# A change to a kernel

A Trainium2 kernel in Tile. Each change is traced through the code before it is run; then its result is given, and at the end why.

## The inputs

From the reference program:

~~~python
kernel_name = 'mk_adaln_attn_ffn_d2_seqx_r4_9a46e1'
~~~

The reference program's inputs, by name, type and shape:

~~~text
x: float32 [8, 512, 256]
cond_512: float32 [8, 128]
itok_BxS_0_999: int32 [8, 512]
itok_BxS_0_4: int32 [8, 512]
cond_64: float32 [8, 64]
fside_Bx32_0: float32 [8, 32]
mask_BxS_ik0: int32 [8, 512]
L0_cond_k_aff_w: float32 [256, 128]
L0_cond_k_aff_b: float32 [256]
L0_cond_k_w: float32 [256, 256]
L0_cond_k_b: float32 [256]
L0_cond_o_aff_w: float32 [256, 128]
L0_cond_o_aff_b: float32 [256]
L0_cond_o_w: float32 [256, 256]
L0_cond_o_b: float32 [256]
L0_attn_w_qkv: float32 [768, 256]
L0_attn_b_qkv: float32 [768]
L0_attn_w1_write: float32 [64, 256]
L0_attn_w2_write: float32 [64, 256]
L0_attn_w1_read: float32 [64, 256]
L0_attn_w2_read: float32 [64, 256]
L0_attn_w_out: float32 [256, 256]
L0_attn_b_out: float32 [256]
L0_attn_decay_logits: float32 [16]
L0_attn_bias_scale: float32 [16]
L0_cond2_pw_g: float32 [250, 256]
L0_cond2_pw_b: float32 [250, 256]
L0_cond2_cp_g: float32 [5, 256]
L0_cond2_cp_b: float32 [5, 256]
L0_cond2_tm_g: float32 [5, 256]
L0_cond2_tm_b: float32 [5, 256]
L0_cond2_ms_g: float32 [3, 256]
L0_cond2_ms_b: float32 [3, 256]
L0_cond2_mem_W1: float32 [128, 256]
L0_cond2_mem_b1: float32 [256]
L0_cond2_mem_W2: float32 [256, 256]
L0_cond2_mem_b2: float32 [256]
L0_cond2_mem_g: float32 [256]
L0_cond2_mem_be: float32 [256]
L0_cond2_noi_W1: float32 [64, 256]
L0_cond2_noi_b1: float32 [256]
L0_cond2_noi_W2: float32 [256, 256]
L0_cond2_noi_b2: float32 [256]
L0_cond2_noi_g: float32 [256]
L0_cond2_noi_be: float32 [256]
L0_cond2_res_W1: float32 [32, 256]
L0_cond2_res_b1: float32 [256]
L0_cond2_res_W2: float32 [256, 256]
L0_cond2_res_b2: float32 [256]
L0_cond2_res_g: float32 [256]
L0_cond2_res_be: float32 [256]
L0_cond2_int_W1: float32 [1536, 256]
L0_cond2_int_b1: float32 [256]
L0_cond2_int_W2: float32 [256, 256]
L0_cond2_int_b2: float32 [256]
L0_cond2_int_g: float32 [256]
L0_cond2_int_be: float32 [256]
L0_cond2_aw: float32 [6]
L0_ffn_Wr: float32 [256, 8]
L0_ffn_br: float32 [8]
L0_ffn_W1: float32 [8, 256, 1024]
L0_ffn_b1: float32 [8, 1024]
L0_ffn_W2: float32 [8, 1024, 256]
L0_ffn_b2: float32 [8, 256]
L1_cond_down_project: float32 [256, 64]
L1_cond_down_gamma: float32 [128, 64]
L1_cond_down_beta: float32 [128, 64]
L1_cond_up_project: float32 [64, 256]
L1_cond_up_gamma: float32 [128, 256]
L1_cond_up_beta: float32 [128, 256]
L1_attn_Wq: float32 [256, 256]
L1_attn_bq: float32 [256]
L1_attn_Wk: float32 [256, 256]
L1_attn_bk: float32 [256]
L1_attn_Wv: float32 [256, 256]
L1_attn_bv: float32 [256]
L1_attn_Wo: float32 [256, 256]
L1_attn_bo: float32 [256]
L1_attn_orf: float32 [64, 16]
L1_cond2_W_dec: float32 [128, 7710]
L1_cond2_b_dec: float32 [7710]
L1_cond2_V: float32 [30, 256]
L1_ffn_weight_q: int8 [256, 256]
L1_ffn_weight_scale: float32 [256]
L1_ffn_bias: float32 [256]
~~~

## The kernel

This version passes the check below. Parts that the changes do not touch are left out, as marked.

~~~python
import itertools
from contextlib import ExitStack
import numpy as np
import concourse.bass as bass
import concourse.tile as tile
from concourse import mybir
from concourse._compat import with_exitstack
from concourse.masks import make_identity
F32 = mybir.dt.float32
BF16 = mybir.dt.bfloat16
I32 = mybir.dt.int32
I8 = mybir.dt.int8
# ... lines 13 to 15 left out
P = 128
NB = 8
S = 512
NT = 4
D = 256
H = 16
# ... lines 22 to 33 left out
def tile_kernel(ctx: ExitStack, tc: tile.TileContext, t, out):
# ... lines 35 to 37 left out
    def pool(ctx, name, bufs=1, side="left", space=None):
        kw = {} if space is None else dict(space=space)
        return ctx.enter_context(tc.tile_pool(name=name, bufs=bufs, side=side, reuse_waits="tile", **kw))
    PSUM = bass.MemoryType.PSUM
    pinned = [None]
    def pin(ins):
        if pinned[0] is not None:
            tc.add_manual_dep(ins.ins, pinned[0].ins.name,
                              mybir.DependencyInfo(mybir.DependencyClass.NoSync,
                                                   mybir.DependencyReason.DATA),
                              reason="order of products")
# ... lines 49 to 61 left out
    def load(pool, name, shape, view=None, dt=F32):
        w = pool.tile(shape, dt, tag="w_" + name, name="w_" + name)
        nc.sync.dma_start(out=w, in_=t[name] if view is None else view)
# ... lines 65 to 84 left out
    def stage_a1(ctx):
        cp = pool(ctx, "a1c")
        wk = pool(ctx, "a1w", 2)
        xp = pool(ctx, "a1x", 1, "right")
        ps_mm = pool(ctx, "a1mm", 2, space=PSUM)
        ps_qk = pool(ctx, "a1qk", 4, space=PSUM)
# ... lines 91 to 98 left out
        kaff = load(xp, "ck_affT", [P, D])
        kaffb = load(xp, "ck_affb", [P, 2])
        kwT = load(xp, "ck_wT", [P, 2, D], rows(t["ck_wT"], 2))
        kb = load(xp, "ck_b", [P, 2])
        xT0 = load_xT(0)
        oaff = load(xp, "co_affT", [P, D])
        oaffb = load(xp, "co_affb", [P, 2])
        owT = load(xp, "co_wT", [P, 2, D], rows(t["co_wT"], 2))
        ob = load(xp, "co_b", [P, 2])
        dlp = load(xp, "dlp", [P, 4])
        bsp = load(xp, "bsp", [P, 4])
# ... lines 110 to 112 left out
        def style(nm, aff, affb, wT):
            st = xp.tile([P, 2, NB], F32, tag="st_" + nm, name="st_" + nm)
# ... lines 115 to 119 left out
            yield st
# ... lines 121 to 126 left out
            for oc in range(2):
                for c in range(2):
                    nc.tensor.matmul(ps[:, oc * NB:(oc + 1) * NB], w2[:, c, oc * P:(oc + 1) * P], st2[:, c],
# ... lines 130 to 132 left out
            yield dm
# ... lines 134 to 144 left out
        NU, NSL = 2, 8
# ... lines 146 to 149 left out
        rawv = raw.rearrange("p h (g t) -> p g h t", t=4)
        e5 = xp.tile([P, 2], F32, tag="e5", name="e5")
        nc.vector.tensor_reduce(e5[:, 0:1], eq[:, 0:4], AX.X, ALU.add)
        nc.vector.tensor_reduce(e5[:, 1:2], eq[:, 8:8 + NSL], AX.X, ALU.add)
        othL = xp.tile([P, 32, 4], BF16, tag="othL", name="othL")
        othR = xp.tile([P, P, 4], BF16, tag="othR", name="othR")
        nc.vector.tensor_scalar(othL, eq[:, 0:4].unsqueeze(1).to_broadcast([P, 32, 4]), e5[:, 0:1], 1e30,
                                ALU.subtract, ALU.mult)
        nc.vector.tensor_copy(othR, eq[:, 0:4].unsqueeze(1).to_broadcast([P, P, 4]))
        othLf = othL.rearrange("p n t -> p (n t)")
        othRf = othR.rearrange("p n t -> p (n t)")
        both = xp.tile([P, 16, 4], BF16, tag="both", name="both")
        nc.vector.tensor_scalar(both, othL[:, 0:16], e5[:, 1:2], None, ALU.add)
        bothf = both.rearrange("p n t -> p (n t)")
        pick = xp.tile([P, NSL, 64], BF16, tag="pick", name="pick")
        nc.vector.tensor_tensor(pick, othRf.rearrange("p (s q) -> p s q", q=64),
                                eq[:, 8:8 + NSL].unsqueeze(2).to_broadcast([P, NSL, 64]), ALU.add)
        nmk = xp.tile([P, NT, 32], BF16, tag="nmk", name="nmk")
        nc.vector.memset(nmk, 0.0)
        nc.vector.memset(nmk[:, :, 0:4], 1.0)
        identb = cp.tile([P, P], BF16, tag="identb", name="identb")
        nc.vector.tensor_copy(identb, ident)
        g16 = [slice(32 * j, 32 * j + 16) for j in range(NT)]
        g32 = [slice(32 * j, 32 * j + 32) for j in range(NT)]
        h64 = [slice(64 * a, 64 * a + 64) for a in range(2)]
        ys = []
        for i in range(2):
            y = xp.tile([P, 2, 1 + S], F32, tag=f"y{i}", name=f"y{i}")
            nc.vector.memset(y[:, :, 0:1], 0.0)
            ys.append(y)
# ... lines 180 to 186 stand in the diff
                self.wm = scaled(b, "wm", kwT, st_k) if b else wm0
            def keys(self, oc):
                b = self.b
                if oc == 0:
                    self.kxF = xp.tile([P, 2, S], F32, tag="big", bufs=2, name=f"kxF{b}")
                ps = mm("kx_ps")
                for c in range(2):
                    pmm(ps, self.wm[:, c, oc * P:(oc + 1) * P], self.xT[:, c], start=c == 0, stop=c == 1)
                nc.scalar.activation(self.kxF[:, oc], ps, AF.Identity, bias=kb[:, oc:oc + 1], scale=dmk[:, oc, b:b + 1])
                if oc == 1:
                    kxd = dr.tile([D, S], F32, tag="kxd", name=f"kxd{b}")
                    ond = self.ond = dr.tile([D, S], F32, tag="ond", name=f"ond{b}")
                    nc.sync.dma_start(out=rows(kxd, 2), in_=self.kxF)
                    self.kxv = kxd.rearrange("(h d) s -> d h s", d=DH)
                    self.onv = ond.rearrange("(h d) s -> d h s", d=DH)
            def raws(self, u):
                for j in range(NT):
                    lo = j * P + u * 64
                    nc.sync.dma_start(out=raw[g16[j]], in_=self.kxv[:, :, lo:lo + 64])
            def spread(self, u):
                T = self.T[u] = xp.tile([P, 2 * NSL, 64], F32, tag="T", bufs=2, name="T")
                Tb = self.Tb[u] = xp.tile([P, 2 * NSL, 64], BF16, tag="Tb", bufs=1, name="Tb")
                nc.scalar.copy(T.rearrange("p g (h t) -> p g h t", t=4), rawv)
                nc.gpsimd.tensor_copy(Tb, T)
            def turned(self, u):
                T = self.T[u]
                Vt = self.Vt[u] = xp.tile([P, NSL, P], F32, tag="Vt", bufs=2, name="Vt")
                for half in range(2):
                    ps = mm("Vt_ps")
# ... lines 216 to 239 stand in the diff
                MT = xp.tile([P, P], BF16, tag="MT", bufs=2, name="MT")
                nc.scalar.copy(MT, pst)
                C = self.C[u] = []
                for a in range(2):
# ... lines 244 to 256 stand in the diff
                if a == 0:
                    self.on = xp.tile([P, H * 64], F32, tag="on", bufs=1, name="on").rearrange("p (h n) -> p h n", h=H)
                on, Vt, E = self.on, self.Vt[u], self.E
                ps = mm("ko_ps")
                for sl in range(NSL):
                    for j in range(NT):
                        pmm(ps[g32[j], sl * 64:(sl + 1) * 64], Vt[h64[a], sl, g32[j]],
                            E[j][h64[a], sl * 64:(sl + 1) * 64], start=sl == 0, stop=sl == NSL - 1)
                z = xp.tile([P, S], F32, tag="z", bufs=1, name="z")
                nc.vector.transpose(z, ps)
                zv = z.rearrange("p (n x) -> p n x", x=32)
                rz = xp.tile([P, 16], F32, tag="rz", bufs=2, name="rz")
                nc.vector.reciprocal(rz, zv[:, :, 16])
                nc.vector.tensor_tensor(zv[:, :, 0:DH], zv[:, :, 0:DH],
                                        rz.unsqueeze(2).to_broadcast([P, 16, DH]), ALU.mult)
                z2 = xp.tile([P, S], F32, tag="z2", bufs=1, name="z2")
                nc.vector.transpose(z2, z)
                nc.gpsimd.tensor_copy(on.rearrange("p h (s a t) -> p s a h t", a=2, t=4)[:, :, a],
                                      z2.rearrange("p (s h t) -> p s h t", s=NSL, t=4))
                if a == 1:
                    for j in range(NT):
                        lo = j * P + u * 64
                        nc.sync.dma_start(out=self.onv[:, :, lo:lo + 64], in_=on[g16[j]])
            def back(self):
                b = self.b
                self.oT = xp.tile([P, 2, S], F32, tag="big", bufs=2, name=f"oT{b}")
                nc.sync.dma_start(out=self.oT, in_=rows(self.ond, 2))
                self.wo = scaled(b, "wo", owT, st_o)
            def result(self, oc):
                b = self.b
                ps = mm("y_ps")
                for c in range(2):
# ... lines 289 to 295 stand in the diff
                conds[b] = Cond(b)
            return conds[b]
        c0, c1 = cond(0), cond(1)
        c0.load()
        c0.keys(0)
        c0.keys(1)
        c0.raws(0)
        c1.load()
        c1.keys(0)
        c1.keys(1)
        wB = load(xp, "wvl", [P, 2, 512], rows(t["wvl"], 2))
        bv = bc(cp, "bv", D)
        wqp = load(xp, "wqp", [P, 2, 512], rows(t["wqp"], 2))
        wkp = load(xp, "wkp", [P, 2, 512], rows(t["wkp"], 2))
        bqp = load(xp, "bqp", [P, 4])
        bkp = load(xp, "bkp", [P, 4])
        bout = bc(cp, "bout", D)
        wout = load(cp, "wout", [P, 2, D], rows(t["wout"], 2))
        for i, nm in enumerate(("pid", "cid", "mid")):
            nc.sync.dma_start(out=ids[:, i], in_=t[nm])
        nc.vector.tensor_scalar(ids[:, 1], ids[:, 1], NMS, None, ALU.mult)
        nc.vector.tensor_tensor(ids[:, 1], ids[:, 1], ids[:, 2], ALU.add)
        nc.vector.tensor_scalar(bqp, bqp, DH ** -0.5, None, ALU.mult)
        def ln_sigmoid(name, l, n):
            o = cp.tile([P, n], F32, tag=name, name=name)
            sp = wk.tile([P, H], F32, tag="sp", name="sp")[:, :n]
            nc.scalar.activation(sp, l, AF.Abs)
            nc.scalar.activation(sp, sp, AF.Exp, scale=-1.0)
            nc.scalar.activation(sp, sp, AF.Ln, bias=1.0)
# ... lines 325 to 345 left out
        ramps = xp.tile([P, NT * 2 * H, 6], F32, tag="L", name="ramps", bufs=1).rearrange("p n e -> p (n e)")
# ... lines 347 to 355 left out
        def decays():
# ... lines 357 to 364 left out
            yield
            for h in range(H):
                nc.scalar.activation(wt[:, h], dif, AF.Exp, scale=lnd[:, h:h + 1])
                if h == 7:
                    yield
            nc.gpsimd.affine_select(wt, wt, pattern=[[0, H], [1, P]], compare_op=ALU.is_gt,
                                    fill=0.0, base=0, channel_multiplier=-1)
            yield
        lines = []
        for i in range(2):
            sl = xp.tile([P, NT, 4, 32], F32, tag=f"ln{i}", name=f"ln{i}")
            nc.gpsimd.memset(sl, 0.0)
            lines.append(sl)
        vones = []
        for i in range(2):
# ... lines 380 to 382 left out
            vones.append(v1)
        above = cp.tile([P, NT * P], BF16, tag="above", name="above")
# ... lines 385 to 391 left out
        for i in range(2):
            nm = cp.tile([P, NT, 4, 32], BF16, tag=f"nm{i}", name=f"nm{i}")
            nc.gpsimd.memset(nm, 0.0)
            nmaxs.append(nm)
        maxs = []
        for i in range(2):
            mx = cp.tile([P, 4, 16], F32, tag=f"mx{i}", name=f"mx{i}")
            nc.gpsimd.memset(mx, -3e38)
            maxs.append(mx)
        def points(b):
            y = ys[b % 2]
            v1 = vones[b % 2]
            pts = xp.tile([P, 2, NT * 2 * H, 4], F32, tag="big", bufs=2, name="pts")
            for j in range(NT):
                lo = 1 + j * P
                psb = mm("vl_ps")
                for c in range(2):
                    pmm(psb[:, :448], y[:, c, lo:lo + P], wB[:, c, :448], start=c == 0, stop=c == 1)
                for c in range(2):
                    pmm(psb[:, 448:], y[:, c, lo - 1:lo - 1 + P], wB[:, c, 448:], start=c == 0, stop=c == 1)
                nc.vector.tensor_tensor(v1[:, j, :, 0:DH],
                                        psb[:, :D].rearrange("p (h d) -> p h d", d=DH),
                                        bv.rearrange("p (h d) -> p h d", d=DH), ALU.add)
                nc.scalar.copy(pts[:, :, j * 2 * H:(j + 1) * 2 * H],
                               psb[:, D:].rearrange("p (a h d) -> p a h d", a=2, d=4))
                if j < NT - 1:
                    yield
            p2, p1 = pts[:, 0], pts[:, 1]
            NL = NT * 2 * H
            L = xp.tile([P, NL, 6], F32, tag="L", name="L", bufs=1)
            M = xp.tile([P, H * 64], F32, tag="on", name="M", bufs=1)[:, :NL * 6].rearrange("p (n e) -> p n e", e=6)
            def products(eng, o, u, v, part):
                if part == 0:
                    eng.tensor_tensor(o[:, :, 0:3], u[:, :, 0:1].to_broadcast([P, NL, 3]), v[:, :, 1:4], ALU.mult)
# ... lines 426 to 437 stand in the diff
            nrm = xp.tile([P, NL], F32, tag="nrm", name="nrm", bufs=1)
            nc.vector.tensor_reduce(nrm, M, AX.X, ALU.add)
            yield
            nc.scalar.activation(nrm, nrm, AF.Sqrt)
            nc.vector.tensor_scalar(nrm, nrm, 1e-12, None, ALU.max)
            nc.vector.reciprocal(nrm, nrm)
            units[b] = L.rearrange("p (t h) e -> p t h e", t=NT), nrm.rearrange("p (t h) -> p t h", t=NT)
            yield
        def tables(b, g):
            y = ys[b % 2]
            L, nrm = units[b]
            new = lambda nm, n=S: wk.tile([P, n], F32, tag=nm, name=nm, bufs=3)
            qt0, qts, ktc, kts, kt1 = tabs[b, g] = \
                new("qt0"), new("qts"), new("ktc"), new("kts"), new("kt1", P)
            gs = slice(g * P, (g + 1) * P)
            for w, q in ((wqp, True), (wkp, False)):
                sl = lines[0 if q else 1]
                hs = slice((0 if q else H) + g * 4, (0 if q else H) + g * 4 + 4)
                for j in range(NT):
                    l6 = L[:, j, hs]
                    nc.gpsimd.tensor_tensor(sl[:, j, :, 16:22], l6 if q else rev6(l6),
                                            nrm[:, j, hs].unsqueeze(2).to_broadcast([P, 4, 6]), ALU.mult)
                ps = mm("qt_ps" if q else "kt_ps")
                for c in range(2):
                    pmm(ps, w[:, c, gs], y[:, c, 1:1 + S], start=c == 0, stop=False)
                for j in range(NT):
                    pmm(ps[:, j * P:(j + 1) * P], sl[:, j].rearrange("p h e -> p (h e)"), ident,
                        start=False, stop=j == NT - 1)
                if q:
                    nc.scalar.activation(qt0, ps, AF.Identity, bias=bqp[:, g:g + 1], scale=sq[:, g:g + 1])
                    for dst, src, n in ((0, 1, 2), (3, 3, 1)):
                        nc.gpsimd.tensor_tensor(
                            qts[:, dst * P:(dst + n) * P].rearrange("p (j q) -> p j q", q=P),
                            qt0[:, src * P:(src + n) * P].rearrange("p (j q) -> p j q", q=P),
                            fq[:, g].unsqueeze(1).to_broadcast([P, n, P]), ALU.mult)
                    nc.scalar.activation(qts[:, 2 * P:3 * P], qts[:, 3 * P:], AF.Copy, scale=far[:, g:g + 1])
                else:
                    nc.vector.scalar_tensor_tensor(
                        kts.rearrange("p (j k) -> p j k", k=P), ps.rearrange("p (j k) -> p j k", k=P),
                        bkp[:, g:g + 1], fk[:, g].unsqueeze(1).to_broadcast([P, NT, P]), ALU.add, ALU.mult)
                    nc.scalar.activation(ktc, ps, AF.Copy, scale=isline)
                    nc.scalar.activation(kt1, kts[:, 0:P], AF.Copy, scale=far[:, g:g + 1])
                yield
        class RowShift:
            def __init__(self, hg, tabs):
# ... lines 483 to 487 left out
                self.mx = maxs[hg % 2]
                self.nm = nmaxs[hg % 2]
            def first(self, gs):
                q, k, mx = self.q, self.k, self.mx
                r16 = {g: slice(32 * g, 32 * g + 16) for g in gs}
                tl = lambda j: slice(j * P, (j + 1) * P)
                bank = lambda nm: {g: ps_qk.tile([P, S], F32, tag="qk", name=nm) for g in gs}
# ... lines 495 to 500 left out
                for g in gs:
                    nc.vector.tensor_reduce(mx[:, g, 0:4], d[g].rearrange("p (j k) -> p j k", k=P), AX.X, ALU.max)
# ... lines 503 to 505 left out
                for g in gs:
                    nc.vector.tensor_reduce(mx[:, g, 7:8], o[g][:, :3 * P], AX.X, ALU.max)
            def second(self, gs):
                q, k, mx = self.q, self.k, self.mx
                r16 = {g: slice(32 * g, 32 * g + 16) for g in gs}
                tl = lambda j: slice(j * P, (j + 1) * P)
                o = {g: ps_qk.tile([P, S], F32, tag="qk", name="mx_m") for g in gs}
                for g in gs:
                    pmm(o[g][:, 0:P], q[r16[g], tl(1)], k[r16[g], 0:P], start=True, stop=False)
                for g in gs:
                    pmm(o[g][:, P:3 * P], q[r16[g], tl(2)], k[r16[g], 0:2 * P], start=False, stop=True)
                for g in gs:
                    nc.vector.tensor_reduce(mx[:, g, 5:14:4],
                                            o[g][:, :3 * P].rearrange("p (j k) -> p j k", k=P), AX.X, ALU.max)
            def done(self):
                nm, mx = self.nm, self.mx
                nc.vector.tensor_tensor(mx[:, :, 6], mx[:, :, 9], mx[:, :, 13], ALU.max)
                nc.vector.tensor_tensor(mx[:, :, 0:4], mx[:, :, 0:4], mx[:, :, 4:8], ALU.max)
                nc.vector.tensor_scalar(nm[:, :, :, 0], mx[:, :, 0:4].rearrange("p g j -> p j g"), -1.0, None,
                                        ALU.mult)
                ps = ps_mm.tile([P, S], BF16, tag="mm", name="nm_t")
                for j in range(NT):
                    ptr(ps[:, j * P:(j + 1) * P], nm[:, j].rearrange("p g e -> p (g e)"), identb)
                mt = wk.tile([P, S], BF16, tag="mt", name="mt")
                nc.scalar.copy(mt, ps)
                return mt
# ... lines 532 to 539 left out
        class Heads:
            def __init__(self, b, hg, tabs, AO, mt):
                self.b, self.hg, self.tabs, self.AO, self.mt = b, hg, tabs, AO, mt
# ... lines 543 to 554 left out
            def scores(self, gs):
                qt0, qts, ktc, kts, kt1 = self.tabs
                kw = dict(skip_group_check=True, start=False)
                return [[((self.d[g], onesb[r32[g]], self.mt[r32[g]]), dict(stop=False, **kw)) for g in gs]] + \
                    [[((self.d[g][:, tl(k)], kts[r16[g], tl(k)], qt0[r16[g], tl(k)]), dict(stop=k == 3, **kw))
                      for g in gs] for k in range(NT)]
            def weights(self, gs):
                for g in gs:
                    e = self.ed[g] = wk.tile([P, NT, P], F32, tag="ed", name="ed", bufs=6)
                    nc.scalar.activation(e.rearrange("p k q -> p (k q)"), self.d.pop(g), AF.Exp)
                    zeroed.append(nc.gpsimd.affine_select(
                        e, e, pattern=[[0, NT], [1, P]], compare_op=ALU.is_ge, fill=0.0, base=0,
                        channel_multiplier=-1))
            def left(self, gs, part):
                qt0, qts, ktc, kts, kt1 = self.tabs
                mt = self.mt
                o = self.o = {g: ps_qk.tile([P, S], F32, tag="qk", name=f"o{part}") for g in gs}
                if part == 0:
                    return [
                        [((o[g][:, 0:3 * P], onesb[r32[g]], mt[r32[g], P:]), dict(start=True, stop=False)) for g in gs],
                        [((o[g][:, 0:P], kts[r32[g], 0:P], qts[r32[g], 0:P]), dict(start=False, stop=False)) for g in gs],
                        [((o[g][:, P:3 * P], kt1[r32[g], :], qts[r32[g], P:3 * P]), dict(start=False, stop=True)) for g in gs]]
                return [
                    [((o[g][:, 0:2 * P], onesb[r32[g]], mt[r32[g], 2 * P:]), dict(start=True, stop=False)) for g in gs],
                    [((o[g][:, 2 * P:3 * P], onesb[r32[g]], mt[r32[g], 3 * P:]), dict(start=False, stop=False)) for g in gs],
                    [((o[g][:, 0:2 * P], kts[r32[g], P:2 * P], qts[r32[g], P:3 * P]), dict(start=False, stop=False)) for g in gs],
                    [((o[g][:, 2 * P:3 * P], kts[r32[g], 2 * P:3 * P], qts[r32[g], 3 * P:]), dict(start=False, stop=True)) for g in gs]]
            def left_weights(self, gs, part):
                for g in gs:
                    e = self.eo[g, part] = wk.tile([P, 3 * P], F32, tag="eo", name="eo", bufs=10)
                    nc.scalar.activation(e, self.o[g][:, :3 * P], AF.Exp)
            def values(self):
                v1 = vones[self.b % 2]
                av = ps_qk.tile([P, S], F32, tag="qk", name="av")
# ... lines 589 to 613 left out
            xr = wk.tile([P, NT, D], F32, tag="xr", name=f"xr{b}", bufs=1)
# ... lines 615 to 618 left out
        def finish(b, AO, xr):
# ... lines 620 to 625 left out
            yield
            for j in range(NT):
# ... lines 628 to 631 left out
                if j == 1:
                    yield
            stored.append(nc.sync.dma_start(out=rows(x1d[b], NT), in_=xr))
            yield
        def states():
# ... lines 637 to 642 left out
            w1 = xp.tile([P, 4, D], F32, tag="Vt", name="mw1", bufs=2)
            vec = [raw.rearrange("p h n -> p (h n)")[:NB].rearrange("p (i f) -> p i f", f=D),
                   xp.tile([P, 4, D], F32, tag="on", bufs=1, name="mvec")[:NB],
                   xp.tile([P, 4, D], F32, tag="T", bufs=2, name="mvec")[:NB]]
# ... lines 647 to 651 left out
            for u, (nm, k, src) in enumerate(zip(names, rows_in, ("sT", "c64T", "fsT"))):
# ... lines 653 to 656 left out
                w2.append(w)
                for i, q in enumerate(("_b2", "_g", "_be")):
                    nc.sync.dma_start(out=vec[u][:, i], in_=t[nm + q].partition_broadcast(NB))
            iwa = xp.tile([P, 4, D], F32, tag="T", bufs=2, name="iwa")
            iwb = xp.tile([P, 4, D], F32, tag="Vt", bufs=2, name="iwb")
            nc.sync.dma_start(out=iwa, in_=rows(t["int_W1"], 12)[:, 4:8])
            nc.sync.dma_start(out=iwb[:, 0:2], in_=rows(t["int_W1"], 12)[:, 8:10])
            for _ in range(6):
                yield
# ... lines 666 to 677 left out
            yield
# ... lines 679 to 687 left out
            yield
# ... lines 689 to 695 left out
            yield
            stat = layernorm_stats(wk, [vec[u][:, 0] for u in range(3)], NB)
            for u in range(3):
                nc.vector.tensor_scalar(vec[u][:, 0], vec[u][:, 0], *stat[u], ALU.subtract, ALU.mult)
                nc.vector.tensor_tensor(vec[u][:, 0], vec[u][:, 0], vec[u][:, 1], ALU.mult)
                nc.vector.tensor_tensor(vec[u][:, 0], vec[u][:, 0], vec[u][:, 2], ALU.add)
            yield
            yield
            ps = mm("mt_ps")
            for q in range(6):
                ptr(ps[:, q * NB:(q + 1) * NB], vec[q // 2][:, 0, (q % 2) * P:(q % 2 + 1) * P], ident[:NB, :NB])
            nc.vector.tensor_copy(vT.rearrange("p q b -> p (q b)"), ps[:, :6 * NB])
            yield
            ps = mm("bi_ps")
            for fc in range(2):
                for q in range(6):
                    w = (iwa[:, q] if q < 4 else iwb[:, q - 4])
                    pmm(ps[:, fc * NB:(fc + 1) * NB], w[:, fc * P:(fc + 1) * P], vT[:, q], start=q == 0, stop=q == 5)
            for fc in range(2):
                nc.vector.tensor_scalar(biasT[:, fc], ps[:, fc * NB:(fc + 1) * NB], ib1[:, fc:fc + 1], None, ALU.add)
            yield
        A, B = (0, 1), (2, 3)
        units, tabs = {}, {}
        steps = [(b, g) for b in range(NB) for g in range(4)]
        def take(gen, n=1):
            for _ in range(n):
                next(gen, None)
        order = [(c0, 0), (c0, 1), (c1, 0), (c1, 1)]
        decay = decays()
        point = points(0)
        def front(k):
            c, u = order[k]
# ... lines 728 to 771 stand in the diff
        point = end = none
        def places(b, g):
# ... lines 774 to 780 stand in the diff
            of_n = lambda name, *a: (lambda: getattr(n, name)(*a))
            of_m = lambda name, *a: (lambda: getattr(m, name)(*a))
            of_y = lambda name, *a: (lambda: getattr(y, name)(*a))
            pt = lambda: take(point)
# ... lines 785 to 827 stand in the diff
            if g == 0:
                AO = wk.tile([P, NT, D], F32, tag="AO", name=f"AO{b}")
                point = points(b + 1) if b + 1 < NB else none
            h = Heads(b, g, tabs.pop((b, g)), AO, mt)
            if g == 3:
                h.xr = residual(b)
            table = tables(*steps[i + 2]) if i + 2 < len(steps) else none
            shift = RowShift((g + 1) % 4, tabs[steps[i + 1]]) if i + 1 < len(steps) else None
            due = places(b, g)
            def place(k):
                for call in due[k]:
                    call()
            together(h.incidence(A), last.left(B, 0) if last else ())
# ... lines 841 to 879 stand in the diff
            last.left_weights(B, part)
        last.values()
        last.gather()
        take(end, 9)
        take(finish(last.b, last.AO, last.xr), 9)
        take(state, 99)
    with ExitStack() as sub:
        stage_a1(sub)
    glob = pool(ctx, "glob2", 1, "right")
    xres = glob.tile([P, NTILE, D], F32, tag="xres", name="xres")
    def load_x(b):
        nc.sync.dma_start(out=xres[:, b * NT:(b + 1) * NT], in_=rows(x1d[b], NT))
    gates = glob.tile([P, 2, NTILE], F32, tag="gates", name="gates")
    yrow = glob.tile([P, 2, NTILE], I32, tag="yrow", name="yrow")
    ysc = [dram.tile([NE * CAP, D], F32, tag=f"ysc{b}", name=f"ysc{b}") for b in range(NB)]
    usc = dram.tile([NB, KF, D + 1], F32, tag="usc", name="usc")
    moe = ctx.enter_context(ExitStack())
    mp2 = pool(moe, "moe2")
    bufT = mp2.tile([P, 2, NE, NB, CAP], F32, tag="bufT", name="bufT")
    lg = mp2.tile([P, NTILE, NE], F32, tag="lg", name="lg")
    top = mp2.tile([P, 2, NTILE], F32, tag="top", name="top")
    keep = mp2.tile([P, 2, NTILE], F32, tag="keep", name="keep")
    def stage_a2(ctx):
        gp = pool(ctx, "a2g", 4, "right")
        up = pool(ctx, "a2u", 2, "right")
        cp = pool(ctx, "a2c")
        wk = pool(ctx, "a2w", 2)
        ps_t = pool(ctx, "a2t", 3, space=PSUM)
        ps_h = pool(ctx, "a2h", 1, space=PSUM)
        ps_o = pool(ctx, "a2o", 2, space=PSUM)
        ps_d = pool(ctx, "a2d", 2, space=PSUM)
        NU = NTILE // 2
        U2 = range(2)
        got = {}
        def gather(u):
            got[u] = [[gp.tile([P, w, D], F32, tag=f"g{k}", name=f"g{k}_{n}") for k, w in enumerate((2, 6))]
                      for n in (2 * u, 2 * u + 1)]
            for k, nm in enumerate(("tab_pw", "tab_cm")):
                for i in U2:
                    n = 2 * u + i
                    yield nc.gpsimd.indirect_dma_start(
# ... lines 921 to 923 left out
        for ins, after in zip(itertools.chain(gather(0), gather(1)), zeroed[-9:-1]):
            tc.add_manual_dep(ins.ins, after.ins.name,
                              mybir.DependencyInfo(mybir.DependencyClass.NoSync, mybir.DependencyReason.DATA),
                              reason="order of gathers")
# ... lines 928 to 933 left out
        iw2 = load(cp, "int_W2", [P, 2, D], rows(t["int_W2"], 2))
# ... lines 935 to 937 left out
        wr = load(cp, "Wr", [P, 2, NE], rows(t["Wr"], 2))
# ... lines 939 to 958 left out
        slot = cp.tile([P, NS], F32, tag="slot", name="slot")
        nc.gpsimd.iota(slot, pattern=[[1, NS]], base=1, channel_multiplier=0,
                       allow_small_or_imprecise_dtypes=True)
# ... lines 962 to 971 left out
        cats, hids, xcs, xh_, hh_, ss_, tt_, xct_, sels, hots = ({} for _ in range(10))
        def turn(u, i):
# ... lines 974 to 976 left out
            js = slice(i * P, (i + 1) * P)
            for h, pair in enumerate(((xres[:, n], ss_.pop(n)), (hh_.pop(n), tt_.pop(n)))):
# ... lines 979 to 981 left out
                nc.scalar.copy(cats[u][:, 4 * h:4 * h + 4, js], ps)
# ... lines 983 to 1014 left out
        def choose(b):
            G = [P, NT, NE]
# ... lines 1017 to 1032 left out
            M = new("M", G)
            nc.vector.tensor_tensor(M, oh[:, 0], oh[:, 1], ALU.add)
            sels[b] = oh, e, M
        def places(b):
            oh, e, M = sels[b]
# ... lines 1038 to 1040 left out
            pmm(pf, tri, M.rearrange("p j e -> p (j e)"), start=True, stop=False)
            for j in range(NT - 1):
                n = NT - 1 - j
                pmm(pf[:, (j + 1) * NE:].rearrange("p (j e) -> p j e", e=NE), ones,
                    M[:, j].unsqueeze(1).to_broadcast([P, n, NE]), start=False, stop=j == NT - 2)
# ... lines 1046 to 1059 left out
        def one_hot(b, js):
            sd = sels[b]
            for j in js:
# ... lines 1063 to 1113 left out
        for it in range(1, NU + 7):
            ok = lambda d: it - d if 0 <= it - d < NU else None
            u, v, w, y, z = (ok(d) for d in range(5))
            if u is not None and u < LEAD:
                u = None
            ahead = gather(it + 1) if LEAD <= it + 1 < NU else None
            if u is None and ahead:
                for _ in ahead:
                    pass
            mv = up.tile([P, 4, 2], F32, tag="mv", name="mv", bufs=4)
            if u is not None:
                bn(mv, [xres[:, 2 * u + i] for i in U2], 0)
            if v is not None:
                turn(v, 0)
            if y is not None:
# ... lines 1129 to 1133 left out
            lo, hi = (0 if u is not None else 2), (4 if y is not None else 2)
            if lo < hi:
                rs = inverse(mv, lo, hi)
            if u is not None:
                normalize((u,), rs, negated_means(mv, rs, 2), ahead)
            if w is not None:
                layer1(w, 0)
            if y is not None:
# ... lines 1142 to 1145 left out
            if u is not None:
                mv2, rs2 = pathway((u,))
            if z is not None:
                logits_turn(z)
            if v is not None:
# ... lines 1151 to 1156 left out
            if w is not None:
                layer1(w, 1)
                silu(w)
            if u is not None:
                compartment((u,), mv2, rs2)
            if z is not None:
# ... lines 1163 to 1171 left out
        G = [P, NTILE, NE]
# ... lines 1173 to 1186 left out
    def fetch(b, i):
# ... lines 1188 to 1190 left out
        yq[n, k] = cr.tile([P, D], F32, tag=f"yg{i}", name=f"yg{i}_{b}", bufs=2 if i < 4 else 1)
# ... lines 1192 to 1198 left out
    def load_c():
        dgb = load(cr, "dgb", [P, 128])
        ugb = load(cr, "ugb", [P, 512])
        dp = load(cr, "dp", [P, 2, 64], rows(t["dp"], 2))
        up = load(cr, "up", [64, D])
        wq = load(cr, "WqT", [P, 2, D], rows(t["WqT"], 2))
        wk_ = load(cr, "WkT", [P, 2, D], rows(t["WkT"], 2))
        wv = load(cr, "WvT", [P, 2, D], rows(t["WvT"], 2))
        wo = load(cr, "WoT", [P, 2, D], rows(t["WoT"], 2))
        bq = load(cr, "bq", [P, 2])
        bk = load(cr, "bk", [P, 2])
# ... lines 1210 to 1217 left out
    def stage_b(ctx):
# ... lines 1219 to 1233 left out
        b1 = load(wp, "b1", [P, NE, 8])
# ... lines 1235 to 1283 left out
    def stage_c(ctx):
# ... lines 1285 to 1295 left out
        V = load(cp, "V", [KF, D])
        wq8 = load(cp, "wq8", [P, 2, D // 4], rows(t["wq8"], 2), dt=I32).bitcast(I8)
# ... lines 1298 to 1317 left out
        for i in range(2):
            kv = cp.tile([P, 2, 2, 4, 32], F32, tag=f"kv{i}", name=f"kv{i}")
            nc.gpsimd.memset(kv, 0.0)
            kvs.append(kv)
            vts.append(cp.tile([P, NT, D], F32, tag=f"cv{i}", name=f"cv{i}"))
# ... lines 1323 to 1330 left out
        def combine(b, js=range(NT)):
            for n in (b * NT + j for j in js):
# ... lines 1333 to 1335 left out
        class Front:
# ... lines 1337 to 1371 left out
            def project(self, nm):
                w, bias = (wq, bq) if nm == "q" else (wk_, bk)
                u = wk.tile([P, 2, S], F32, tag=nm + "T", name=nm + "T")
# ... lines 1375 to 1386 left out
            def values(self, js):
                v1 = vts[self.b % 2]
                for j in js:
# ... lines 1390 to 1393 left out
            def kfeatures(self, c):
# ... lines 1395 to 1398 left out
                for j in range(NT):
                    js = slice(j * P, (j + 1) * P)
                    for r in range(4):
                        pmm(ps[r][:, js], kT[R4[r], c, js], bdf[R4[r]], start=j == 0, stop=False)
                    for r in range(4):
                        pmm(ps[r][:, js], kT2[R4[r], c, js], bnf[R4[r]], start=False, stop=j == 3)
# ... lines 1405 to 1436 left out
            def keyvalues_turned(self):
# ... lines 1438 to 1441 left out
                pt = ps.rearrange("p (u e) -> p u e", e=32)
                kvf = kv.rearrange("p u c r e -> p (u c r) e")
                nc.vector.tensor_copy(kvf[0:64, :, 0:16], pt[0:64, :, 0:16])
                nc.scalar.copy(kvf[64:128, :, 16:32], pt[64:128, :, 16:32])
# ... lines 1446 to 1451 left out
                at = self.at = wk.tile([P, 2, S], F32, tag="at", name="at")
# ... lines 1453 to 1467 left out
            def out(self, js):
                for j in js:
                    n = self.b * NT + j
                    ps = small("wo_ps")
                    for c in range(2):
                        pmm(ps[:, :D], self.at[:, c, j * P:(j + 1) * P], wo[:, c], start=c == 0, stop=c == 1)
                    nc.vector.tensor_tensor(xres[:, n], xres[:, n], ps[:, :D], ALU.add)
# ... lines 1475 to 1587 left out
def pack(i):
    f = lambda a: np.ascontiguousarray(a)
    col = lambda a: f(a.reshape(-1, P).T)
# ... lines 1591 to 1593 left out
    d["x"], d["xT"] = f(x), f(x.T)
    d["sT"] = f(i["cond_512"].T)
    p = "L0_cond_"
    d["ck_affT"], d["ck_affb"] = f(i[p + "k_aff_w"].T), col(i[p + "k_aff_b"])
    d["ck_wT"], d["ck_b"] = f(i[p + "k_w"].T), col(i[p + "k_b"])
    d["co_affT"], d["co_affb"] = f(i[p + "o_aff_w"].T), col(i[p + "o_aff_b"])
    d["co_wT"], d["co_b"] = f(i[p + "o_w"].T), col(i[p + "o_b"])
# ... lines 1601 to 1606 left out
    d["wqp"], d["wkp"] = slots(w[:D].T), slots(w[D:2 * D].T)
# ... lines 1608 to 1611 left out
    d["wvl"] = f(np.concatenate([w[2 * D:], i[p + "w2_read"], i[p + "w2_write"],
                                 i[p + "w1_read"], i[p + "w1_write"]], 0).T)
    d["bv"] = f(b[2 * D:])
    d["wout"], d["bout"] = f(i[p + "w_out"].T), i[p + "b_out"]
    d["dl"] = i[p + "decay_logits"]
    ids = lambda a: f(a.reshape(-1, P).T)
    d["pid"], d["cid"], d["mid"] = ids(i["itok_BxS_0_999"]), ids(i["itok_BxS_0_4"]), ids(i["mask_BxS_ik0"])
    d["c64T"], d["fsT"] = f(i["cond_64"].T), f(i["fside_Bx32_0"].T)
# ... lines 1620 to 1640 left out
    for q in "qkvo":
        d[f"W{q}T"] = f(i[p + "W" + q].T)
    d["bq"], d["bk"] = col(i[p + "bq"]), col(i[p + "bk"])
    d["bv1"], d["bo"] = i[p + "bv"], i[p + "bo"]
    d["orfT"] = f(i[p + "orf"].T)
    p = "L1_cond2_"
    d["W_dec"] = f(i[p + "W_dec"].reshape(P, D + 1, KF).transpose(0, 2, 1))
    d["b_dec"] = f(i[p + "b_dec"].reshape(D + 1, KF).T)
    d["V"] = i[p + "V"]
    p = "L1_ffn_"
    d["wq8"] = f(i[p + "weight_q"].T).view(np.int32)
# ... lines 1652 to 1667 left out
~~~

## The check

Each version is built for the chip and then run in the instruction-level simulator with its race detector on. The run must end, and the outputs must be finite and agree with the reference within bounds. A version can fail by a data race, a semaphore race, a deadlock, NaN or inf, wrong values, a read of memory that it has not written, or a refusal by the build. The simulator fills memory that was never written with NaN and refuses most reads of bytes that still belong to an earlier tile. Tile gives a tile its slot at its first write; tiles of one tag take their slots in the order in which the code first writes them, while other ready work may be reordered; a deadlock over slots is found when the kernel is built.

## Change 1, to the kernel above

~~~diff
--- before.py
+++ after.py
@@ -180,7 +180,7 @@
         class Cond:
             def __init__(self, b):
                 self.b = b
-                self.T, self.Tb, self.Vt, self.mx, self.C, self.E = {}, {}, {}, {}, {}, {}
+                self.T, self.Tb, self.Vt, self.C, self.E = {}, {}, {}, {}, {}
             def load(self):
                 b = self.b
                 self.xT = load_xT(b) if b else xT0
@@ -216,24 +216,21 @@
                     for i in range(4):
                         ptr(ps[:, i * P:(i + 1) * P], T[:, (half * 4 + i) * 2:(half * 4 + i) * 2 + 2].rearrange("p g r -> p (g r)"), ident)
                     nc.scalar.copy(Vt[:, half * 4:half * 4 + 4].rearrange("p s e -> p (s e)"), ps)
-            def gram(self, ps, M, js):
+            def gram(self, ps, M):
                 for sl in range(NSL):
                     for a in range(2):
-                        for j in js:
+                        for j in range(NT):
                             m = M[g16[j], 2 * sl + a]
                             pmm(ps[j][h64[a], sl * 64:(sl + 1) * 64], m, m, start=False, stop=sl == NSL - 1)
-            def largest(self, u, js):
-                if js[0] == 0:
-                    self.mx[u] = xp.tile([P, NT, NSL], F32, tag="kmx", bufs=2, name="kmx")
-                mx = self.mx[u]
-                ps = {j: ps_qk.tile([P, S], F32, tag="qk", name="ks_b") for j in js}
-                for j in js:
+            def largest(self, u):
+                mx = xp.tile([P, NT, NSL], F32, tag="kmx", bufs=2, name="kmx")
+                ps = [ps_qk.tile([P, S], F32, tag="qk", name="ks_b") for j in range(NT)]
+                for j in range(NT):
                     pmm(ps[j], othLf[g32[j]], othRf[g32[j]], start=True, stop=False)
-                self.gram(ps, self.Tb[u], js)
-                for j in js:
+                self.gram(ps, self.Tb[u])
+                for j in range(NT):
                     nc.vector.tensor_reduce(mx[:, j], ps[j].rearrange("p (s q) -> p s q", q=64), AX.X, ALU.max)
-                if js[0] == 2:
-                    nc.vector.tensor_scalar(nmk[:, :, 8:8 + NSL], mx, -1.0, None, ALU.mult)
+                nc.vector.tensor_scalar(nmk[:, :, 8:8 + NSL], mx, -1.0, None, ALU.mult)
             def shift(self, u):
                 pst = ps_mm.tile([P, S], BF16, tag="mm", name="nmk_t")[:, :P]
                 ptr(pst, nmk.rearrange("p j e -> p (j e)"), identb)
@@ -244,13 +241,13 @@
                     c = xp.tile([P, NSL, 64], BF16, tag=f"C{a}", bufs=1, name=f"C{a}")
                     nc.gpsimd.tensor_tensor(c, pick, MT[:, h64[a]].unsqueeze(1).to_broadcast([P, NSL, 64]), ALU.mult)
                     C.append(c.rearrange("p s q -> p (s q)"))
-            def weights(self, u, js):
-                ps = {j: ps_qk.tile([P, S], F32, tag="qk", name="ks_f") for j in js}
+            def weights(self, u):
+                ps = [ps_qk.tile([P, S], F32, tag="qk", name="ks_f") for j in range(NT)]
                 for a in range(2):
-                    for j in js:
+                    for j in range(NT):
                         pmm(ps[j][h64[a]], bothf[g32[j]], self.C[u][a][g32[j]], start=True, stop=False)
-                self.gram(ps, self.T[u], js)
-                for j in js:
+                self.gram(ps, self.T[u])
+                for j in range(NT):
                     self.E[j] = xp.tile([P, S], F32, tag="kE", bufs=4, name="kE")
                     self.latest = nc.scalar.activation(self.E[j], ps[j], AF.Exp, scale=DH ** -0.5)
             def out(self, u, a):
@@ -289,7 +286,6 @@
                     pmm(ps, self.wo[:, c, oc * P:(oc + 1) * P], self.oT[:, c], start=c == 0, stop=c == 1)
                 nc.vector.tensor_scalar(ys[b % 2][:, oc, 1:1 + S], ps, dmo[:, oc, b:b + 1],
                                         ob[:, oc:oc + 1], ALU.mult, ALU.add)
-        L, R = (0, 1), (2, 3)
         conds = {}
         def cond(b):
             if b not in conds:
@@ -426,12 +422,10 @@
                 else:
                     eng.tensor_tensor(o[:, :, 3:5], u[:, :, 1:2].to_broadcast([P, NL, 2]), v[:, :, 2:4], ALU.mult)
                     eng.tensor_tensor(o[:, :, 5:6], u[:, :, 2:3], v[:, :, 3:4], ALU.mult)
-            for part in range(2):
-                products(nc.gpsimd, L, p1, p2, part)
-            products(nc.vector, M, p2, p1, 0)
-            yield
-            products(nc.vector, M, p2, p1, 1)
-            yield
+            for o, u, v in ((L, p1, p2), (M, p2, p1)):
+                for part in range(2):
+                    products(nc.gpsimd, o, u, v, part)
+                yield
             nc.vector.tensor_tensor(L, L, M, ALU.subtract)
             nc.gpsimd.tensor_tensor(M, L, L, ALU.mult)
             yield
@@ -728,44 +722,42 @@
             c.spread(u)
             if k + 1 < len(order):
                 order[k + 1][0].raws(order[k + 1][1])
-            c.largest(u, L)
-            c.largest(u, R)
+            c.largest(u)
             c.turned(u)
         front(0)
         c0.shift(0)
-        for k in range(4):
+        for k in range(3):
             c, u = order[k]
-            if k + 1 < 4:
-                front(k + 1)
-            c.weights(u, L)
-            if k == 3:
-                take(point)
-            c.weights(u, R)
+            front(k + 1)
+            c.weights(u)
             with tc.issue_after(c.latest.ins):
                 take(decay)
-            if k + 1 < 4:
-                order[k + 1][0].shift(order[k + 1][1])
-            if k == 3:
-                take(point)
+            order[k + 1][0].shift(order[k + 1][1])
             c.out(u, 0)
-            if k == 3:
-                take(point)
             c.out(u, 1)
             if k == 1:
                 c0.back()
-            if k == 2:
-                c0.result(0)
-                c0.result(1)
-        take(point, 99)
+        c1.weights(1)
+        for oc in range(2):
+            c0.result(oc)
+        take(point, 2)
+        c1.out(1, 0)
+        take(point)
+        c1.out(1, 1)
+        take(point)
         cond(2).load()
         cond(2).keys(0)
-        for st_ in steps[:2]:
-            take(tables(*st_), 99)
+        cond(2).keys(1)
+        cond(2).raws(0)
+        take(point, 99)
+        take(tables(*steps[0]), 99)
         state = states()
         shift = RowShift(0, tabs[steps[0]])
+        table = tables(*steps[1])
         for gs in (A, B):
             shift.first(gs)
             shift.second(gs)
+            take(table)
         mt = shift.done()
         none = iter(())
         last = done = None
@@ -774,7 +766,7 @@
             n = cond(b + 2) if b + 2 < NB else None
             m = cond(b + 3) if b + 3 < NB else None
             y = cond(b + 1) if b + 1 < NB else None
-            out = [[] for _ in range(6)]
+            out = [[] for _ in range(9)]
             def put(k, of, *calls):
                 if of is not None:
                     out[k].extend(calls)
@@ -785,43 +777,41 @@
             fin = lambda: take(end)
             st = lambda: take(state)
             if g == 0:
-                put(0, n, of_n("keys", 1), of_n("raws", 0))
                 put(0, y, of_y("back"))
-                put(2, y, of_y("result", 0))
-                put(3, y, of_y("result", 1))
-                put(4, y, pt)
+                put(3, y, of_y("result", 0))
+                put(4, y, of_y("result", 1))
                 put(5, y, pt)
-                put(5, n, of_n("spread", 0), of_n("raws", 1))
+                put(6, n, of_n("spread", 0), of_n("raws", 1))
+                put(8, y, pt)
             elif g == 1:
-                put(0, y, pt)
-                out[0].append(fin)
-                put(1, y, pt)
-                put(2, n, of_n("largest", 0, L), of_n("turned", 0))
                 put(2, y, pt)
-                put(3, n, of_n("largest", 0, R))
                 put(3, y, pt)
                 out[4].append(fin)
                 put(4, y, pt)
-                put(5, n, of_n("shift", 0), of_n("spread", 1))
                 out[5].append(fin)
                 put(5, y, pt)
+                put(6, y, pt)
+                put(7, n, of_n("largest", 0))
+                out[8].append(fin)
+                put(8, y, pt)
             elif g == 2:
-                put(0, n, of_n("weights", 0, L))
-                put(1, n, of_n("weights", 0, R))
-                put(2, n, of_n("out", 0, 0))
-                put(3, n, of_n("out", 0, 1), of_n("largest", 1, L))
-                put(4, n, of_n("largest", 1, R))
-                put(5, n, of_n("turned", 1))
+                put(0, n, of_n("shift", 0))
+                put(1, n, of_n("weights", 0))
+                put(2, n, of_n("turned", 0), of_n("spread", 1))
+                put(4, n, of_n("out", 0, 0))
+                put(5, n, of_n("out", 0, 1))
+                put(6, m, of_m("load"))
+                put(7, n, of_n("largest", 1))
+                put(8, m, of_m("keys", 0))
             else:
                 put(0, n, of_n("shift", 1))
-                put(1, n, of_n("weights", 1, L))
-                put(2, n, of_n("weights", 1, R))
-                put(3, n, of_n("out", 1, 0))
-                put(4, n, of_n("out", 1, 1))
-                put(4, m, of_m("load"))
-                put(5, m, of_m("keys", 0))
-            if n is None:
-                for k in range(6):
+                put(1, n, of_n("weights", 1))
+                put(2, n, of_n("turned", 1))
+                put(4, n, of_n("out", 1, 0))
+                put(5, n, of_n("out", 1, 1))
+                put(8, m, of_m("keys", 1), of_m("raws", 0))
+            if n is None and (y is None or g > 1):
+                for k in (2, 3, 4, 5, 8):
                     out[k].append(st)
             return out
         for i, (b, g) in enumerate(steps):
@@ -841,39 +831,40 @@
             h.decay(A)
             if last:
                 last.left_weights(B, 0)
-            take(table)
+            place(0)
+            take(table, 2)
+            place(1)
+            place(2)
             if shift:
                 shift.first(A)
-            place(0)
             together(h.scores(A), last.left(B, 1) if last else ())
             if last:
                 last.left_weights(B, 1)
             h.weights(A)
             if shift:
                 shift.second(A)
-            place(1)
+            place(3)
             if last:
                 last.values()
             if shift:
                 shift.first(B)
-            place(2)
+            place(4)
+            if shift:
+                shift.second(B)
             together(h.incidence(B), h.left(A, 0))
             h.decay(B)
             h.left_weights(A, 0)
-            if shift:
-                shift.second(B)
-            take(table)
+            place(5)
+            mt = shift.done() if shift else None
             together(h.scores(B), h.left(A, 1))
             h.left_weights(A, 1)
             h.weights(B)
-            mt = shift.done() if shift else None
-            place(3)
             if last:
                 last.gather()
                 if last.hg == 3:
                     end = finish(last.b, last.AO, last.xr)
-            place(4)
-            place(5)
+            for k in range(6, 9):
+                place(k)
             last = h
         for part in range(2):
             together(last.left(B, part))
~~~

### Trace

1. The diff, hunk by hunk.
- `Cond.__init__` drops `self.mx`. `gram`, `largest` and `weights` lose `js` and run `range(NT)`, so `largest` and `weights` each open four `qk` banks instead of two. `kmx` becomes local.
- `L, R` is removed.
- `points`: M's products move from `nc.vector` to `nc.gpsimd`.
- Prologue: three loop trips plus an unrolled fourth, `decay` taken three times not four, `cond(2).keys(1)` and `raws(0)` moved here, and `tables(*steps[1])` split over the two `RowShift` halves.
- `places`: nine lists, redistributed; states start only for `g > 1` at b=6.
- Main loop: the second `take(table)` joins the first before `last.left(B, 1)`, as `take(table, 2)`; `shift.second(B)` and `shift.done()` move earlier.

2. Names first. `c.largest(u)`, `c.weights(u)` and the `put` tuples `("largest", 0)`, `("weights", 1)` match the new signatures. `ps` is now a list, indexed by j. `L` in `points` and `tables` is local. `out` has 9 lists; `put` uses at most 8; places 0 to 5 are called inline and 6 to 8 in the loop, once each.

3. New operands. M's products read `pts` and write a view of the `on` tile, all SBUF. Of the memories, the Trainium skill's GPSIMD page bars only PSUM, so where these operands lie is legal. `eng.tensor_tensor` already served `nc.gpsimd` for L.

4. Does `points` still finish in time? It yields at j=0,1,2, then after L's products, after M's, after the square, after the reduce and at the end: 8. In the loop g=0 gives places 5 and 8 (2), g=1 gives 2,3,4,5,6,8 (6). `units[b+1]` is thus set at the end of g=1, and the first reader is `tables(b+1, 0)`, traced at step (b,2). In the prologue the takes are 2+1+1, then 99, before `take(tables(*steps[0]), 99)`. Both `result` calls precede the first point, in the prologue and at places 3 and 4 before 5.

5. `tables` yields once per weight, so two takes complete it. Prologue: `tabs[steps[0]]` whole, `tabs[steps[1]]` over the two `take(table)`. Step i makes i+2, and `RowShift` at step i reads i+1, which exists. The counts agree.

6. `decay`: printed yields are three (before the loop over h, at h == 7, after `affine_select`), and three trips take it. The select is in the third. Lines 357 to 364 are left out; no printed line shows a fourth yield, so on the printed lines `wt` is complete.

7. Cond order in the loop, for n = b+2: `spread(0)` at g0/6, `largest(0)` g1/7, `shift(0)` g2/0, `weights(0)` g2/1, `turned(0)` then `spread(1)` g2/2, `out(0,·)` g2/4 and 5, `largest(1)` g2/7, `shift(1)` g3/0, `weights(1)` g3/1, `turned(1)` g3/2, `out(1,·)` g3/4 and 5. `nmk` is read by `shift(0)` before `largest(1)` rewrites it. `Tb` (1 slot): its read at g1/7 precedes the rewrite at g2/2. `T` and `Vt` have two slots. `C` is used at g2/1 before g3/0. m's `keys` at g2/8 and g3/8 and `raws(0)` at g3/8 make m ready to be n next; for b=0, cond(2) got these in the prologue. `raw` was last read by n's `spread(1)` at g2/2.

8. Tag `big` (2 slots), in the loop: oT(b+1) lives from g0/0 to g0/4, pts(b+1) from g0/5 to g1, xT(m) from g2/6 to g3/8, kxF(m) from g2/8 to g3/8. Prologue: xT0, kxF0, xT1, kxF1, oT0, pts0, xT2, kxF2; oT0 ends with the `result` calls before kxF2. In the loop never three. Tag `on` (1 slot): M in g1, `out` in g2 and g3. States' `mvec` takes it at (6,2), after M of points(7) at (6,1) and cond(7)'s outputs at b=5. Later states also reuse `raw`, `T` and `Vt`, whose Cond uses ended at b=5.

9. Could having both table halves before `last.left(B, 1)` lock? At step i, kts(i+2) needs the slot of kts(i-1) (`bufs=3`), which `left(B, 1)` still reads. The product order recorded by `pin` puts table k's products before `left(B, 1)`. Those products need only `w`, `y`, `lines`, `ident` and an `mm` bank, not the kts slot. What waits is the vector write of kts, which holds its kt_ps bank; other ready work may pass it. Between lie `place(1)`, `place(2)` and `shift.first(A)`. At g=2 `turned` needs two Vt_ps in turn, at g=1 `points` one vl_ps; the second `mm` slot, freed once qt0 is read out, serves them since slots come from a free pool. None of these reads kts(i+2): `shift.first` uses i+1. So `left(B, 1)` is reached and the slot frees.

10. Four `qk` banks at once. At places 7 (`largest`), `last.gather()` has gone before, so av is consumed, and the last o banks have their `left_weights`. At place 1 (`weights`), o of `left(B, 0)` is emptied by `last.left_weights(B, 0)`, and av is not yet opened. Remaining holders: `h.d` for A, written by `incidence(A)` and held until `h.weights(A)`, whose scores come after. If d had the `qk` tag, 2+4 would exceed 4 and nothing could free them, because `gram` needs all four open.

11. Where d is allocated lies in lines 543 to 554, left out. The printed pools take 2 (`mm`) + 4 (`qk`) = 6 of the 8 banks the Trainium skill's PSUM page gives, so two more banks for d would fit; lines 91 to 98, left out, may hold such a pool. The printed lines therefore show no lock, though they cannot exclude one.

12. Remaining spots. `shift.done()` needs `second(B)`, now before `incidence(B)`. `mt` (2 slots): mt(i+1) is written after `last.left(B, 1)`, the last reader of mt(i-1). `h.mt` was bound at construction. `ed` at 6: four of last plus two of A, consumed by `last.values()`. `fin` is still taken three times, and `end` is set in g=0 before g=1. `vones` for b+1 is written at place 5, after `last.values()`.

13. Weighing: each moved read has its writer first in code order, and Tile adds the waits. The riskiest new access is the four-bank `weights` at place 1 while d is live, closed only if d has its own two banks; next is kts(i+2), closed by the free `mm` slot. The forecast is a pass, with a slot deadlock as the main alternative.

Verdict before the run: it passes the check (chance of passing: 73 in 100).

### Result

The version passed the check. It also gave the right result on a Trainium2 chip.

## Why change 1 passed

A near version deadlocked:

~~~text
DeadlockException: Deadlock detected!
Tile M_12024 (needed by I-12105, InstTensorTensor from kernel.py::421) is waiting for a slot of tag 'on' of pool 'a1x' (bufs=1); all of that tag's slots are held by mvec_11646.
Tile xr7_13533 (needed by I-13534, InstDMACopy from kernel.py::609) is waiting for a slot of tag 'xr' of pool 'a1w' (bufs=1); all of that tag's slots are held by xr6_12526.
If the tiles on a line above must be live at the same time, raise bufs= for their tag or give some of them another tag.
  line 1657, in kernel: build(nc, arrays, out)
  line 1649, in build: with tile.TileContext(nc) as tc:
~~~

From that version to this one:

~~~diff
--- before.py
+++ after.py
@@ -741,5 +741,5 @@
         for oc in range(2):
             c0.result(oc)
-        take(point, 4)
+        take(point, 2)
         c1.out(1, 0)
         take(point)
@@ -791,5 +791,4 @@
                 out[5].append(fin)
                 put(5, y, pt)
-                put(6, n, of_n("spread", 1))
                 put(6, y, pt)
                 put(7, n, of_n("largest", 0))
@@ -799,5 +798,5 @@
                 put(0, n, of_n("shift", 0))
                 put(1, n, of_n("weights", 0))
-                put(2, n, of_n("turned", 0))
+                put(2, n, of_n("turned", 0), of_n("spread", 1))
                 put(4, n, of_n("out", 0, 0))
                 put(5, n, of_n("out", 0, 1))
@@ -812,5 +811,5 @@
                 put(5, n, of_n("out", 1, 1))
                 put(8, m, of_m("keys", 1), of_m("raws", 0))
-            if n is None:
+            if n is None and (y is None or g > 1):
                 for k in (2, 3, 4, 5, 8):
                     out[k].append(st)
~~~

The tightest place is tag `on` of pool `a1x`, which has one slot. It is shared by the `on` tile of `Cond.out`, by `M` in `points`, and by `mvec` in `states`. `if n is None and (y is None or g > 1):` keeps `mvec` apart from the other two: at b=6 it starts the states only at g=2. By then `points(7)` has made its last read of `M`, the `tensor_reduce` taken at (6,1), place 6. The outputs of cond(7) ran at b=5.

The near version had only `if n is None:`, so the states started at (6,0), place 2. Their first printed segment loads `vec`, whose second entry holds `on`. `M` of `points(7)` is first written at (6,1), place 4, while the layernorm and transposes that read `mvec` come later in the code. The message names this: `M_12024` waits for `on`, held by `mvec_11646`. Likely the products recorded by `pin` ordered the states' later work behind work needing `M`, closing the cycle. The wait of `xr7_13533` on `xr6_12526` is likely a follow-on.

The rule comes from the message and the check: a slot stays held until its tile's accesses end, and same-tag tiles are first written in code order.

The trace in hindsight. Step 8 decided it: "States' `mvec` takes it at (6,2), after M of points(7) at (6,1)", which is exactly what the near version broke. Step 4's eight yields recount correctly. Step 9 is incomplete: `left(B, 1)` also reads `qts`, so the writes of qts(i+2) wait as well, and `turned` runs at place 2 of g=3 too. Steps 10 and 11 rested on left-out lines for where `d` lives; the pass shows that four `qk` banks at place 1 can be had, without showing which pool holds `d`. Step 6's third `take(decay)` rested on lines left out too; the right result settles that `wt` was complete. The pass settles step 9's conclusion, that no lock arises there, for this build. Step 13 ranked those above the `on` slot, which is where the near version failed.

To carry over. When a change moves the start of a generator that takes a single-slot tag, list every other tile of that tag in code order and check that each one's last reader comes before the next one's first write, above all in the last trips, where the guard differs.
